# A change to a kernel

A Trainium2 kernel in raw Bass. Each change is traced through the code before it is run; then its result is given, and at the end why.

## The inputs

From the reference program:

~~~python
kernel_name = 'mk_gnn_ffn_d1_gnn_r32_d85fd0'
~~~

The reference program's inputs, by name, type and shape:

~~~text
x: float32 [625, 512]
src: int32 [10625]
dst: int32 [10625]
edge_type_8: int32 [10625]
L0_gnn_W_self: float32 [512, 512]
L0_gnn_b_self: float32 [512]
L0_gnn_W_rel: float32 [16, 512, 512]
L0_gnn_b_rel: float32 [16, 512]
L0_ffn_router_w: float32 [16, 512]
L0_ffn_gate_w: float32 [16, 512, 1024]
L0_ffn_up_w: float32 [16, 512, 1024]
L0_ffn_down_w: float32 [16, 1024, 512]
~~~

## The kernel

This version passes the check below. Parts that the changes do not touch are left out, as marked.

~~~python
from contextlib import ExitStack
import concourse.bass as bass
from concourse import mybir
F32 = mybir.dt.float32
F32R = mybir.dt.float32r
F16 = mybir.dt.float16
I32 = mybir.dt.int32
U32 = mybir.dt.uint32
ALU = mybir.AluOpType
ACT = mybir.ActivationFunctionType
AX = mybir.AxisListType
P = 128
N, D = 625, 512
TP, T = 125, 5
KC = D // P
R = 8
E = 10625
EP, EC = 125, 85
# ... lines 19 to 22 left out
IN_DIR = [sum(T * c for d, _, _, c in SPANS if d == way) for way in range(2)]
# ... lines 24 to 26 left out
HOT, HOT_SETS = 5, 3
LISTS = ((1, 5.5), (18, 2.5))
# ... lines 29 to 34 left out
NX, F = 16, 1024
SLOTS = T * P
FC = F // P
MAXOV = (2 * N - NX) // P
TILES = NX + MAXOV
LISTED = TILES + 1
FIXED = 1
AHEAD = 8
GROUPS = NX + FIXED
MAIN = 112
LN_EPS = 1e-5
def build(nc, x, src, dst, edge_type, w_self, b_self, w_rel, b_rel, router_w, gate_w, up_w, down_w, out):
    ctx = ExitStack()
    with ctx:
        def sb(name, shape, dt, c=ctx):
            return c.enter_context(nc.sbuf_tensor(name, shape, dt))
        def ps(name, shape, dt, c):
            return c.enter_context(nc.psum_tensor(name, shape, dt))
# ... lines 53 to 59 stand in the diff
        xn_whole = sb("xn_whole", [P, T, D], F32)
        xn = xn_whole[0:TP]
        logits = sb("logits", [TP, T, NX], F32)
# ... lines 63 to 66 left out
        before = sb("before", [TP, TP], F16)
        ones16 = sb("ones16", [TP, TP], F16)
        slot_iota = sb("slot_iota", [TP, P], F16)
# ... lines 70 to 75 stand in the diff
        x_loaded, edge_loaded, small_loaded = sem("x_loaded"), sem("edge_loaded"), sem("small_loaded")
        first_w_loaded, carry_loaded, xt_ready = sem("first_w_loaded"), sem("carry_loaded"), sem("xt_ready")
        bias_loaded, bias_hi, bias_ready = sem("bias_loaded"), sem("bias_hi"), sem("bias_ready")
        var_ready, root_ready, scale_ready, ln_ready = sem("var_ready"), sem("root_ready"), sem("scale_ready"), sem("ln_ready")
        tr_full, tr_hi = sem("tr_full"), sem("tr_hi")
        hot_ready, totals_full, totals_ready = sem("hot_ready"), sem("totals_full"), sem("totals_ready")
        ranks_full, ranks_taken, counts_full = sem("ranks_full"), sem("ranks_taken"), sem("counts_full")
        gathered = [sem(f"gathered{i}") for i in range(ROWS)]
        steps = sem("steps")
# ... lines 85 to 96 left out
        spare_cleared = sem("spare_cleared")
        ln2_stored, gap_ready, exp_ready = sem("ln2_stored"), sem("gap_ready"), sem("exp_ready")
        mask_ready, rank_full, places_ready = sem("mask_ready"), sem("rank_full"), sem("places_ready")
        slots_full, slots_ready, list_ready = sem("slots_full"), sem("slots_ready"), sem("list_ready")
# ... lines 101 to 106 left out
        token_rows_ready, rows_seen, tokens_loaded = sem("token_rows_ready"), sem("rows_seen"), sem("tokens_loaded")
        xt_full, xt_hi_ready, xt_lo_ready = sem("xt_full"), sem("xt_hi_ready"), sem("xt_lo_ready")
        silu_ready, hid_ready = sem("silu_ready"), sem("hid_ready")
        ht_full, ht_hi_ready, ht_lo_ready = sem("ht_full"), sem("ht_hi_ready"), sem("ht_lo_ready")
        y_copied, y_added, all_added = sem("y_copied"), sem("y_added"), sem("all_added")
# ... lines 112 to 117 stand in the diff
            instruction.then_inc(chain[name], 1)
            engine.wait_ge(chain[name], steps_done[name])
        with ExitStack() as g:
# ... lines 121 to 142 left out
            with ExitStack() as f:
# ... lines 144 to 153 left out
                shift = sb("shift", [TP, T], F32, f)
# ... lines 155 to 157 left out
                totals = sb("totals", [EC, BUCKETS], F16, f)
# ... lines 159 to 165 stand in the diff
                p_ranks = ps("p_ranks", [P, 3, 512], F32, f)
# ... lines 167 to 175 left out
                def _(sp):
# ... lines 177 to 186 left out
                    for t in range(T):
                        sp.dma_start(carry[:, t], b_self.rearrange("(a d) -> a d", a=1).to_broadcast([TP, D])).then_inc(carry_loaded, 16)
                    sp.dma_start(router_t[:], router_w.rearrange("(c p) e -> p c e", p=P)).then_inc(small_loaded, 16)
# ... lines 190 to 199 stand in the diff
                @block.gpsimd
                def _(pool):
                    q = nc.gpsimd
                    q.memset(bias_f[:], 0.0).then_inc(edge_consts, 1)
                    q.iota(iota_i[:], [[1, P]], base=0, channel_multiplier=0).then_inc(consts_ready, 1)
# ... lines 205 to 227 left out
                    q.tensor_copy(seg_iota[:], iota_i[:, 1:1 + TP])
# ... lines 229 to 234 stand in the diff
                    q.tensor_copy(tile_iota[:], iota_i[0:1, 0:LISTED])
# ... lines 236 to 294 left out
                    def ranks(k):
                        d, n, past = PARTS_OF[k]
                        dve.wait_ge(ranks_full, k + 1)
                        into = rank_part[:] if k == 2 else place_in[:, d]
                        v.tensor_reduce(into, p_ranks[0:EP, 0:past - n, 0:T * EC].rearrange("p n (b c) -> p c n b", b=T),
                                        AX.XY, ALU.max).then_inc(ranks_taken, 1)
# ... lines 301 to 367 left out
                    def ranks(k):
                        _, n, past = PARTS_OF[k]
                        if k:
                            pe.wait_ge(ranks_taken, k)
                        for s in range(n, past):
                            in_span = bucket_hot[:, T * s:T * (s + 1)].rearrange("p b c -> p (b c)")
                            m.matmul(p_ranks[0:EP, s - n, 0:T * EC], before[:], in_span, start=True, stop=False)
                            m.matmul(p_ranks[0:EP, s - n, 0:T * EC], big16[:], in_span, start=False, stop=False)
                            for b in range(T):
                                i = m.matmul(p_ranks[0:EP, s - n, b * EC:(b + 1) * EC],
                                             totals[:, T * s + b:T * s + b + 1].to_broadcast([EC, EP]), before[0:EC, 0:EC],
                                             start=False, stop=(b == T - 1))
                        i.then_inc(ranks_full, 1)
# ... lines 381 to 680 left out
        with ExitStack() as g:
            stage = {"g": stage_gate[:], "u": sb("stage_up", [P, KC, F], F32, g)[:],
                     "d": sb("stage_down", [P, FC, D], F32, g)[:]}
# ... lines 684 to 690 stand in the diff
            share = sb("share", [P, LISTED], F32, g)
            xs_hi = sb("xs_hi", [P, KC, P], F32R, g)
            xs_lo = sb("xs_lo", [P, KC, P], F32R, g)
            silu = sb("silu", [P, F], F32, g)
            hid = sb("hid", [P, F], F32, g)
            gate_ahead = sb("gate_ahead", [P, 2 * F], F32, g)
# ... lines 697 to 701 left out
            picked = sb("picked", [TP, 2, T, NX], F32, g)
            rest_whole = sb("rest_whole", [P, T, NX], F32, g)
            rest = rest_whole[0:TP]
            spare = rest_whole[:].rearrange("p t e -> p (t e)")
# ... lines 706 to 730 stand in the diff
            tile_column = sb("tile_column", [1, LISTED], I32, g)
            later_tiles = sb("later_tiles", [1, 1], I32, g)
# ... lines 733 to 735 left out
            def half(ap, k, i):
# ... lines 737 to 744 left out
            with ExitStack() as f:
                p_gate = ps("p_gate", [P, F], F32, f)
                p_up = ps("p_up", [P, F], F32, f)
                p_ht = ps("p_ht", [P, F], F32, f)
                p_x = ps("p_x", [P, 512], F32, f)
                p_y = ps("p_y", [P, 512], F32, f)
# ... lines 751 to 756 stand in the diff
                    def load(k, e, i):
                        sp.dma_start(half(stage[k], k, i), w_piece(k, e, i)).then_inc(loaded[k][i], 16)
# ... lines 759 to 765 stand in the diff
                        for i in range(2):
                            sp.wait_ge(split_lo[k], 2 * e - 1 + i)
                            load(k, expert, i)
# ... lines 769 to 776 stand in the diff
                    for part in (slice(0, MAIN), slice(MAIN, TP)):
# ... lines 778 to 783 stand in the diff
                            sp.wait_ge(split_lo[k], 2 * e - 1 + i)
                            sp.sem_inc(split_seen, 1)
# ... lines 786 to 797 left out
                        reload_or_keep("u", e + 2)
# ... lines 799 to 804 stand in the diff
                        next_tiles(e)
# ... lines 806 to 808 left out
                    expert = listed(AHEAD + 1)
# ... lines 810 to 821 left out
                def _(pool):
                    q = nc.gpsimd
                    def gather(e):
                        pool.wait_ge(token_rows_ready, e)
# ... lines 826 to 846 stand in the diff
                    pool.sem_inc(all_added, 1)
# ... lines 848 to 860 stand in the diff
                        dve.wait_ge(done["u"], e + 1)
                        for i in range(2):
                            dve.wait_ge(silu_ready, 2 * e + i + 1)
                            v.tensor_tensor(hid[:, i * 512:(i + 1) * 512], silu[:, i * 512:(i + 1) * 512], p_up[:, i * 512:(i + 1) * 512],
                                            ALU.mult).then_inc(hid_ready, 1)
                    def h_low(e):
                        for i in range(2):
                            dve.wait_ge(ht_hi_ready, 2 * e + i + 1)
# ... lines 869 to 874 stand in the diff
                    for c in range(2):
                        src_logits = logits[:] if c == 0 else rest
                        link("dve", dve, v.tensor_reduce(best[:, c], src_logits, AX.X, ALU.max))
                        link("dve", dve, v.tensor_tensor(cand[:], src_logits, wide(best[:, c]), ALU.not_equal))
                        link("dve", dve, v.scalar_tensor_tensor(cand[:], cand[:], float(NX), iota, ALU.mult, ALU.add))
# ... lines 880 to 957 stand in the diff
                        x_low(e)
# ... lines 959 to 962 left out
                    def body(e, nth):
# ... lines 964 to 967 left out
                        next_inputs(e + 1)
# ... lines 969 to 985 stand in the diff
# ... lines 986 to 993 left out
                def _(act):
                    s = nc.scalar
                    def high(k, e, i, past=False):
                        if is_ahead(k, e):
                            act.wait_ge(ahead_loaded[i], 16)
                        elif k == "g" and past:
                            act.wait_ge(loaded[k][i], 16 * e)
                        else:
                            act.wait_ge(loaded[k][i], 16 * e + 16)
                        s.copy(half(w_hi[k][:], k, i), staged(k, e, i)).then_inc(split_hi[k], 1)
# ... lines 1004 to 1016 stand in the diff
                        if not (isinstance(e, int) and e == 0):
                            act.wait_ge(hid_ready, 2 * e)
                        for i in range(2):
                            s.activation(silu[:, i * 512:(i + 1) * 512], p_gate[:, i * 512:(i + 1) * 512], ACT.Silu).then_inc(silu_ready, 1)
# ... lines 1021 to 1024 left out
                    def y_copy(e, first):
                        column = listed(tile_column, e, T * NX - 1)
# ... lines 1027 to 1029 left out
                        s.copy(rows_of_out[:], slot_rows[:, 1, bass.ds(column, 1)])
# ... lines 1031 to 1054 stand in the diff
                        high("u", e, 1)
                    def body(e, nth, past=False):
                        h_high(e - 1)
                        if nth != 1:
                            y_copy(e - 2, nth == 2)
                            high("d", e - 1, 0)
# ... lines 1061 to 1066 stand in the diff
                    high("d", 0, 1)
# ... lines 1068 to 1073 stand in the diff
                    body(AHEAD - 1, None)
# ... lines 1075 to 1085 left out
                    y_copy(n - 1, False)
# ... lines 1087 to 1111 stand in the diff
                                                 start=(c == 0 and x_part is xs_hi and w_part is w_hi),
                                                 stop=(c == KC - 1 and x_part is xs_lo))
                        i.then_inc(done[k], 1)
                    def turn_tokens(e):
                        pe.wait_ge(tokens_loaded, 16 * e)
# ... lines 1117 to 1125 left out
                    def down(e, first, last=False):
# ... lines 1127 to 1130 left out
                        for c in range(FC):
# ... lines 1132 to 1134 left out
                            m.matmul(p_y[:], hs_hi[:, c], hi[:, c], start=(c == 0), stop=False)
# ... lines 1136 to 1158 stand in the diff
                    with pe.Fori(2, n - 1) as e:
# ... lines 1160 to 1182 left out
~~~

## The check

Each version is built for the chip and then run in the instruction-level simulator with its race detector on. The run must end, and the outputs must be finite and agree with the reference within bounds. A version can fail by a data race, a semaphore race, a deadlock, NaN or inf, wrong values, a read of memory that it has not written, or a refusal by the build. The simulator fills memory that was never written with NaN and refuses most reads of bytes that still belong to an earlier tile.

## Change 1, to the kernel above

~~~diff
--- before.py
+++ after.py
@@ -53,7 +53,8 @@
         def sem(name):
             return ctx.enter_context(nc.semaphore(name))
         h_dram = nc.dram_tensor("h_dram", [1 + 2 * R * N, D], F32).ap()
-        token_dram = nc.dram_tensor("token_dram", [N + 1, D + NX], F32).ap()
+        token_dram = nc.dram_tensor("token_dram", [N + 1, D], F32).ap()
+        share_dram = nc.dram_tensor("share_dram", [N + 1, NX], F32).ap()
         ident = sb("ident", [P, P], F32)
         ones = sb("ones", [P, P], F32)
         x2 = sb("x2", [TP, T, D], F32)
@@ -70,6 +71,7 @@
         expert_iota = sb("expert_iota", [TP, NX], F32)
         tile_iota = sb("tile_iota", [1, LISTED], F32)
         token_id = sb("token_id", [TP, T], F32)
+        token_id16 = sb("token_id16", [TP, T], F16)
         spare_row = sb("spare_row", [P, 1], F32)
         chain = {e: sem(f"{e}_chain") for e in ("dve", "act", "pool")}
         consts_ready, edge_consts = sem("consts_ready"), sem("edge_consts")
@@ -112,6 +114,10 @@
         x2_stored, out_rows_ready = sem("x2_stored"), sem("out_rows_ready")
         shares_ready, shares_stored = sem("shares_ready"), sem("shares_stored")
         first_hot_ready, first_shares_full = sem("first_hot_ready"), sem("first_shares_full")
+        early_mask_ready, early_rank_full, second_hot_ready = sem("early_mask_ready"), sem("early_rank_full"), sem("second_hot_ready")
+        second_rows_full, rank_ready = sem("second_rows_full"), sem("rank_ready")
+        groups_ready, list_counted = sem("groups_ready"), sem("list_counted")
+        second_share_loaded, shares_loaded = sem("second_share_loaded"), sem("shares_loaded")
         steps_done = {"dve": 0, "act": 0, "pool": 0}
         def link(name, engine, instruction):
             steps_done[name] += 1
@@ -159,7 +165,7 @@
                 crow = sb("crow", [1, BUCKETS], F32, f)
                 per_block = sb("per_block", [1, 2, BUCKETS], F32, f)
                 bias_f = sb("bias_f", [P, D], F32, f)
-                zero_rows = sb("zero_rows", [P, D + NX], F32, f)
+                zero_rows = sb("zero_rows", [P, D], F32, f)
                 token_id_i = sb("token_id_i", [TP, T], I32, f)
                 spare_row_i = sb("spare_row_i", [P, 1], I32, f)
                 p_t = ps("p_t", [P, 2, 512], F32, f)
@@ -190,10 +196,11 @@
                     sp.wait_ge(route_consts, 1)
                     sp.dma_start(out[N:N + P, :], zero_rows[:, 0:D]).then_inc(spare_cleared, 16)
                     sp.dma_start(token_dram[0:1, :], zero_rows[0:1]).then_inc(spare_cleared, 16)
+                    sp.dma_start(share_dram[0:1, :], zero_rows[0:1, 0:NX]).then_inc(spare_cleared, 16)
                     sp.dma_start(h_dram[0:1, :], zero_rows[0:1, 0:D]).then_inc(spare_cleared, 16)
                     for i in range(2):
                         sp.dma_start(stage_gate[:, 2 * i:2 * i + 2], gate_w[0][i]).then_inc(loaded["g"][i], 16)
-                    sp.wait_ge(spare_cleared, 48)
+                    sp.wait_ge(spare_cleared, 64)
                     sp.wait_ge(small_loaded, 16)
                     sp.wait_ge(carry_loaded, 16 * T)
                     sp.wait_ge(first_w_loaded, 16)
@@ -229,6 +236,7 @@
                     q.iota(token_id_i[:], [[TP, T]], base=1, channel_multiplier=1)
                     link("pool", pool, q.iota(spare_row_i[:], [[0, 1]], base=N + 1, channel_multiplier=1))
                     q.tensor_copy(token_id[:], token_id_i[:])
+                    q.tensor_copy(token_id16[:], token_id_i[:])
                     q.tensor_copy(spare_row[:], spare_row_i[:])
                     q.tensor_copy(expert_iota[:], iota_i[0:TP, 0:NX])
                     q.tensor_copy(slot_iota[:], iota_i[0:TP, 0:P])
@@ -684,7 +692,10 @@
             shape = {"g": [P, KC, F], "u": [P, KC, F], "d": [P, FC, D]}
             w_hi = {k: sb(f"{k}_hi_sb", shape[k], F32R, g) for k in "gud"}
             w_lo = {k: sb(f"{k}_lo_sb", shape[k], F32R, g) for k in "gud"}
-            tokens = sb("tokens", [P, D + NX], F32, g)
+            tokens = sb("tokens", [P, D], F32, g)
+            share_rows = sb("share_rows", [P, NX], F32, g)
+            second_share_rows = sb("second_share_rows", [P, NX], F32, g)
+            rows_of_second = sb("rows_of_second", [P, 1], I32, g)
             slot_rows = sb("slot_rows", [P, 2, T * NX], F32, g)
             rows_of_tokens = sb("rows_of_tokens", [P, 1], I32, g)
             rows_of_out = sb("rows_of_out", [P, 1], I32, g)
@@ -706,25 +717,31 @@
             cand = sb("cand", [TP, T, NX], F32, g)
             hot = sb("hot", [TP, 2, T, NX], F32, g)
             mask = sb("mask", [TP, T + 1, NX], F16, g)
-            slot_hot = silu[0:TP].bitcast(F16)[:, 0:2 * T * P].rearrange("p (c n) -> p c n", c=2 * T)
+            slot_hot = gate_ahead[0:TP, 960:1600].bitcast(F16).rearrange("p (c n) -> p c n", c=2 * T)
             named = sb("named", [TP, 2, T, NX], F32, g)
             tag = sb("tag", [TP, 2 * T, T, NX], F16, g)
             best = sb("best", [TP, 2, T], F32, g)
             choice = sb("choice", [TP, 2, T], F32, g)
             rank = sb("rank", [TP, T + 1, NX], F32, g)
-            shares = picked
+            shares = gate_ahead[0:TP, 1760:1920].rearrange("p (c t e) -> p c t e", c=2, t=T)
             place = sb("place", [TP, 2, T], F32, g)
             nth_tile = sb("nth_tile", [TP, 2, T], F32, g)
             step = sb("step", [TP, 2, T], F32, g)
-            first_place = sb("first_place", [TP, T], F32, g)
+            above = gate_ahead[0:TP, 1600:1760].rearrange("p (c t e) -> p c t e", c=2, t=T)
+            n_above = sb("n_above", [TP, 2, T], F32, g)
+            early_mask = sb("early_mask", [TP, 2, T], F16, g)
+            early_place = sb("early_place", [TP, 2, T], F32, g)
+            more = sb("more", [TP, NX], F32, g)
+            in_nth = sb("in_nth", [TP, T, 2 * T], F32, g)
             first_hot = gate_ahead[0:TP, 0:T * P].rearrange("p (t n) -> p t n", t=T)
+            second_hot = gate_ahead[0:TP, T * P:2 * T * P].bitcast(F16)[:, 0:T * P].rearrange("p (t n) -> p t n", t=T)
             weight = sb("weight", [TP, 2, T], F32, g)
             gap = sb("gap", [TP, T], F32, g)
             idle = sb("idle", [TP, T], F32, g)
             extra = sb("extra", [TP, NX], F32, g)
             in_group = sb("in_group", [TP, GROUPS], F32, g)
             upto = sb("upto", [TP, 2, GROUPS], F32, g)
-            le = hid[0:1, 0:2 * LISTED * GROUPS].rearrange("p (a i g) -> p a i g", a=2, i=LISTED)
+            le = xn_whole[0:1].rearrange("p t d -> p (t d)")[:, 0:2 * LISTED * GROUPS].rearrange("p (a i g) -> p a i g", a=2, i=LISTED)
             list_f = sb("list_f", [1, 4, LISTED], F32, g)
             tile_kept = sb("tile_kept", [1, LISTED], I32, g)
             tile_expert = sb("tile_expert", [1, LISTED], I32, g)
@@ -751,6 +768,9 @@
                 p_rank = p_ht[0:TP, 0:(T + 1) * NX].rearrange("p (t e) -> p t e", t=T + 1)
                 p_slots = p_ht[:, 512:512 + T * NX]
                 p_shares = p_y[:, 0:1]
+                p_early = p_y[0:TP, 0:2 * T].rearrange("p (e t) -> p e t", e=2)
+                p_second_rows = p_ht[:, 640:641]
+                p_first = [a[:, 0:2 * P] for a in (p_x, p_y)]
                 block = f.enter_context(nc.Block())
                 @block.sync
                 def _(sp):
@@ -759,7 +779,7 @@
                     token_rows = token_dram[1:N + 1].rearrange("(t p) d -> p t d", p=TP)
                     out_rows = out[0:N].rearrange("(t p) d -> p t d", p=TP)
                     for part in (slice(0, MAIN), slice(MAIN, TP)):
-                        sp.dma_start(token_rows[part, :, 0:D], xn[part]).then_inc(ln2_stored, 16)
+                        sp.dma_start(token_rows[part], xn[part]).then_inc(ln2_stored, 16)
                     load("u", 0, 0)
                     load("u", 0, 1)
                     def reload(k, e, expert):
@@ -769,8 +789,6 @@
                     def listed(e):
                         return sp.value_load(tile_expert[0:1, bass.ds(e, 1)], min_val=0, max_val=NX - 1)
                     reload("g", 1, 1)
-                    sp.wait_ge(shares_ready, 1)
-                    sp.dma_start(token_rows[:, :, D:D + NX], shares[:, 0]).then_inc(shares_stored, 16)
                     load("d", 0, 0)
                     load("d", 0, 1)
                     reload("u", 1, 1)
@@ -778,6 +796,8 @@
                         sp.dma_start(out_rows[part], x2[part]).then_inc(x2_stored, 16)
                     sp.wait_ge(list_ready, 1)
                     n = sp.value_load(later_tiles[:], min_val=0, max_val=MAXOV) + NX
+                    sp.wait_ge(shares_ready, 1)
+                    sp.dma_start(share_dram[1:N + 1].rearrange("(t p) e -> p t e", p=TP), shares[:, 0]).then_inc(shares_stored, 16)
                     def reload_or_keep(k, e):
                         expert, kept = listed(e), sp.value_load(tile_kept[0:1, bass.ds(e, 1)], min_val=0, max_val=1)
                         for i in range(2):
@@ -799,6 +819,7 @@
                     expert = listed(AHEAD)
                     sp.wait_ge(ln2_stored, 32)
                     sp.wait_ge(first_shares_full, 1)
+                    sp.wait_ge(shares_stored, 16)
                     for i in range(2):
                         sp.dma_start(ahead[i], w_piece("g", expert, i)).then_inc(ahead_loaded[i], 16)
                     with sp.Fori(2, AHEAD - 2) as e:
@@ -826,21 +847,96 @@
                         pool.sem_inc(rows_seen, 1)
                         q.indirect_dma_start(tokens[:], None, token_dram, bass.IndirectOffsetOnAxis(ap=rows_of_tokens[:].bitcast(U32), axis=0)
                                              ).then_inc(tokens_loaded, 16)
+                    def gather_shares(e):
+                        q.indirect_dma_start(share_rows[:], None, share_dram, bass.IndirectOffsetOnAxis(ap=rows_of_tokens[:].bitcast(U32), axis=0)
+                                             ).then_inc(shares_loaded, 16)
                     def add_rows(e):
                         pool.wait_ge(y_copied, e + 1)
                         pool.sem_inc(rows_seen, 1)
                         q.indirect_dma_start(out, bass.IndirectOffsetOnAxis(ap=rows_of_out[:].bitcast(U32), axis=0), y_sb[:], None,
                                              compute_op=ALU.add).then_inc(y_added, 16)
+                    q.memset(mask[:, T], 0.0)
+                    iota = expert_iota[:].unsqueeze(1).to_broadcast([TP, T, NX])
+                    def wide(a):
+                        return a.unsqueeze(2).to_broadcast([TP, T, NX])
+                    pool.wait_ge(mask_ready, 1)
+                    q.tensor_tensor(gap[:], best[:, 1], best[:, 0], ALU.subtract).then_inc(gap_ready, 1)
+                    for c in range(2):
+                        q.tensor_tensor(named[:, c], hot[:, c], wide(token_id[:]), ALU.mult)
                     pool.wait_ge(ln2_stored, 32)
+                    pool.wait_ge(token_rows_ready, 1)
+                    pool.sem_inc(rows_seen, 1)
+                    q.indirect_dma_start(tokens[:], None, token_dram, bass.IndirectOffsetOnAxis(ap=rows_of_second[:].bitcast(U32), axis=0)
+                                         ).then_inc(tokens_loaded, 16)
+                    pool.wait_ge(rank_ready, 1)
+                    n_tok, n_extra, cum = rank[:, T], extra[:], upto
+                    q.memset(in_group[:, 0:FIXED], 1.0)
+                    link("pool", pool, q.tensor_scalar(n_extra, n_tok, float(P), None, ALU.is_gt))
+                    for k in range(2, T):
+                        link("pool", pool, q.tensor_scalar(more[:], n_tok, float(k * P), None, ALU.is_gt))
+                        link("pool", pool, q.tensor_tensor(n_extra, n_extra, more[:], ALU.add))
+                    q.tensor_scalar(in_group[:, FIXED:NX], n_extra[:, FIXED:NX], 1.0, None, ALU.add)
+                    link("pool", pool, q.tensor_copy(in_group[:, NX:GROUPS], n_extra[:, 0:FIXED]))
+                    link("pool", pool, q.tensor_copy(cum[:, 0], in_group[:]))
+                    shifts = (1, 2, 4, 8, 16)
+                    for k, shift in enumerate(shifts):
+                        a, b = cum[:, k % 2], cum[:, (k + 1) % 2]
+                        q.tensor_copy(b[:, 0:shift], a[:, 0:shift])
+                        link("pool", pool, q.tensor_tensor(b[:, shift:GROUPS], a[:, shift:GROUPS], a[:, 0:GROUPS - shift], ALU.add))
+                    pool.sem_inc(groups_ready, 1)
+                    end = cum[:, len(shifts) % 2]
+                    group, begin, within, beyond = [list_f[:, k] for k in range(4)]
+                    for c in range(2):
+                        i = q.tensor_tensor(picked[:, c], hot[:, c], rank[:, 0:T], ALU.mult)
+                    link("pool", pool, i)
+                    for half in (8, 4, 2):
+                        link("pool", pool, q.tensor_tensor(picked[:, :, :, 0:half], picked[:, :, :, 0:half], picked[:, :, :, half:2 * half], ALU.add))
+                    link("pool", pool, q.tensor_tensor(place[:], picked[:, :, :, 0], picked[:, :, :, 1], ALU.add))
+                    link("pool", pool, q.tensor_scalar(nth_tile[:], place[:], float(P), None, ALU.is_ge))
+                    for k in range(2, T):
+                        link("pool", pool, q.tensor_scalar(step[:], place[:], float(k * P), None, ALU.is_ge))
+                        link("pool", pool, q.tensor_tensor(nth_tile[:], nth_tile[:], step[:], ALU.add))
+                    link("pool", pool, q.tensor_scalar(step[:], nth_tile[:], -float(P), None, ALU.mult))
+                    link("pool", pool, q.tensor_tensor(step[:], step[:], place[:], ALU.add))
+                    nths, names = nth_tile[:].rearrange("p c t -> p (c t)"), named[:].rearrange("p c t e -> p (c t) e")
+                    steps = step[:].rearrange("p c t -> p (c t)")
+                    for c in range(2 * T):
+                        q.tensor_scalar(slot_hot[:, c], slot_iota[:], steps[:, c:c + 1], None, ALU.is_equal)
+                    for j in range(T):
+                        link("pool", pool, q.tensor_scalar(in_nth[:, j], nths, float(j), None, ALU.is_equal))
+                        i = q.tensor_tensor(tag[:, :, j], in_nth[:, j].unsqueeze(2).to_broadcast([TP, 2 * T, NX]), names, ALU.mult)
+                    i.then_inc(places_ready, 1)
+                    pool.wait_ge(list_counted, 1)
+                    q.tensor_scalar(beyond, group, float(NX), None, ALU.is_ge)
+                    link("pool", pool, q.tensor_tensor(within, tile_iota[:], begin, ALU.subtract))
+                    q.tensor_scalar(tile_kept[:], within, 0.0, None, ALU.is_gt)
+                    link("pool", pool, q.tensor_scalar(begin, beyond, -float(NX), None, ALU.mult))
+                    link("pool", pool, q.tensor_tensor(group, group, begin, ALU.add))
+                    link("pool", pool, q.tensor_tensor(within, within, beyond, ALU.add))
+                    link("pool", pool, q.tensor_scalar(within, within, float(T - 1), None, ALU.min))
+                    q.tensor_copy(tile_expert[:], group)
+                    link("pool", pool, q.tensor_scalar(within, within, float(NX), None, ALU.mult))
+                    link("pool", pool, q.tensor_tensor(begin, within, group, ALU.add))
+                    q.tensor_copy(tile_column[:], begin)
+                    q.tensor_scalar(later_tiles[:], end[0:1, GROUPS - 1:GROUPS], float(NX), None, ALU.subtract).then_inc(list_ready, 1)
+                    pool.wait_ge(slots_ready, 1)
+                    link("pool", pool, q.tensor_scalar(spare[:], slot_rows[:, 0], 0.0, spare_row[:, 0:1], ALU.is_equal, ALU.mult))
+                    link("pool", pool, q.tensor_scalar(slot_rows[:, 1], slot_rows[:, 0], -1.0, None, ALU.add))
+                    q.tensor_tensor(slot_rows[:, 1], slot_rows[:, 1], spare[:], ALU.add).then_inc(out_rows_ready, 1)
+                    gather(2)
                     pool.wait_ge(shares_stored, 16)
-                    for e in range(1, 4):
-                        gather(e)
+                    q.indirect_dma_start(second_share_rows[:], None, share_dram, bass.IndirectOffsetOnAxis(ap=rows_of_second[:].bitcast(U32), axis=0)
+                                         ).then_inc(second_share_loaded, 16)
+                    gather_shares(2)
+                    gather(3)
+                    gather_shares(3)
+                    pool.wait_ge(list_ready, 1)
                     pool.wait_ge(x2_stored, 32)
-                    pool.wait_ge(list_ready, 1)
                     n = pool.value_load(later_tiles[:], min_val=0, max_val=MAXOV) + NX
                     with pool.Fori(4, n) as e:
                         add_rows(e - 4)
                         gather(e)
+                        gather_shares(e)
                     for k in range(4, 0, -1):
                         add_rows(n - k)
                     pool.wait_ge(y_added, 16 * n)
@@ -848,13 +944,16 @@
                 @block.vector
                 def _(dve):
                     v = nc.vector
-                    v.memset(mask[:, T], 0.0)
                     def low(k, e, i):
                         dve.wait_ge(split_hi[k], 2 * e + i + 1)
                         v.tensor_tensor(half(w_lo[k][:], k, i), staged(k, e, i), half(w_hi[k][:], k, i).bitcast(F32),
                                         ALU.subtract).then_inc(split_lo[k], 1)
+                    def first_x_low(h):
+                        dve.wait_ge(xt_hi_ready, h + 1)
+                        v.tensor_tensor(xs_lo[:, 2 * h:2 * h + 2].rearrange("p c n -> p (c n)"), p_first[h],
+                                        xs_hi[:, 2 * h:2 * h + 2].rearrange("p c n -> p (c n)").bitcast(F32), ALU.subtract).then_inc(xt_lo_ready, 1)
                     def x_low(e):
-                        dve.wait_ge(xt_hi_ready, e + 1)
+                        dve.wait_ge(xt_hi_ready, e + 2)
                         v.tensor_tensor(xs_lo[:].rearrange("p c n -> p (c n)"), p_x[:], xs_hi[:].rearrange("p c n -> p (c n)").bitcast(F32),
                                         ALU.subtract).then_inc(xt_lo_ready, 1)
                     def hidden(e):
@@ -869,6 +968,24 @@
                             v.tensor_tensor(hs_lo[:, 4 * i:4 * i + 4].rearrange("p c n -> p (c n)"), p_ht[:, i * 512:(i + 1) * 512],
                                             hs_hi[:, 4 * i:4 * i + 4].rearrange("p c n -> p (c n)").bitcast(F32),
                                             ALU.subtract).then_inc(ht_lo_ready, 1)
+                    first_two = logits[:, :, 0:2].rearrange("p t e -> p e t")
+                    link("dve", dve, v.tensor_tensor(above, logits[:].unsqueeze(1).to_broadcast([TP, 2, T, NX]),
+                                                     first_two.unsqueeze(3).to_broadcast([TP, 2, T, NX]), ALU.is_gt))
+                    link("dve", dve, v.tensor_tensor(above[:, 1, :, 0], logits[:, :, 0], logits[:, :, 1], ALU.is_ge))
+                    link("dve", dve, v.tensor_reduce(n_above[:], above, AX.X, ALU.add))
+                    v.tensor_scalar(early_mask[:], n_above[:], 2.0, None, ALU.is_lt).then_inc(early_mask_ready, 1)
+                    dve.wait_ge(early_rank_full, 1)
+                    dve.wait_ge(early_mask_ready, 1)
+                    link("dve", dve, v.scalar_tensor_tensor(early_place[:], p_early, 1.0, early_mask[:], ALU.add, ALU.mult))
+                    for t in range(T):
+                        i = v.tensor_scalar(first_hot[:, t], slot_iota[:], 1.0, early_place[:, 0, t:t + 1], ALU.add, ALU.is_equal)
+                    i.then_inc(first_hot_ready, 1)
+                    for t in range(T):
+                        i = v.tensor_scalar(second_hot[:, t], slot_iota[:], 1.0, early_place[:, 1, t:t + 1], ALU.add, ALU.is_equal)
+                    i.then_inc(second_hot_ready, 1)
+                    low("g", 0, 0)
+                    first_x_low(0)
+                    low("g", 0, 1)
                     iota = expert_iota[:].unsqueeze(1).to_broadcast([TP, T, NX])
                     def wide(a):
                         return a.unsqueeze(2).to_broadcast([TP, T, NX])
@@ -880,78 +997,11 @@
                         link("dve", dve, v.tensor_reduce(choice[:, c], cand[:], AX.X, ALU.min))
                         link("dve", dve, v.tensor_tensor(hot[:, c], iota, wide(choice[:, c]), ALU.is_equal))
                         if c == 0:
+                            first_x_low(1)
                             link("dve", dve, v.scalar_tensor_tensor(rest, hot[:, 0], -3.0e38, logits[:], ALU.mult, ALU.add))
                     v.tensor_tensor(mask[:, 0:T], hot[:, 0], hot[:, 1], ALU.add).then_inc(mask_ready, 1)
-                    v.tensor_tensor(gap[:], best[:, 1], best[:, 0], ALU.subtract).then_inc(gap_ready, 1)
-                    for c in range(2):
-                        v.tensor_tensor(named[:, c], hot[:, c], wide(token_id[:]), ALU.mult)
-                    dve.wait_ge(rank_full, 1)
-                    link("dve", dve, v.tensor_copy(rank[:], p_rank))
-                    dve.wait_ge(mask_ready, 1)
-                    link("dve", dve, v.scalar_tensor_tensor(first_place[:], rank[:, 0:T, 0], 1.0, mask[:, 0:T, 0], ALU.add, ALU.mult))
-                    for t in range(T):
-                        i = v.tensor_scalar(first_hot[:, t], slot_iota[:], 1.0, first_place[:, t:t + 1], ALU.add, ALU.is_equal)
-                    i.then_inc(first_hot_ready, 1)
-                    low("g", 0, 0)
-                    for c in range(2):
-                        i = v.tensor_tensor(picked[:, c], hot[:, c], rank[:, 0:T], ALU.mult)
-                    link("dve", dve, i)
-                    link("dve", dve, v.tensor_reduce(place[:], picked[:], AX.X, ALU.add))
-                    link("dve", dve, v.tensor_scalar(nth_tile[:], place[:], float(P), None, ALU.is_ge))
-                    for k in range(2, T):
-                        link("dve", dve, v.scalar_tensor_tensor(nth_tile[:], place[:], float(k * P), nth_tile[:], ALU.is_ge, ALU.add))
-                    link("dve", dve, v.scalar_tensor_tensor(step[:], nth_tile[:], -float(P), place[:], ALU.mult, ALU.add))
-                    nths, names = nth_tile[:].rearrange("p c t -> p (c t)"), named[:].rearrange("p c t e -> p (c t) e")
-                    steps = step[:].rearrange("p c t -> p (c t)")
-                    for c in range(2 * T):
-                        v.tensor_scalar(slot_hot[:, c], slot_iota[:], steps[:, c:c + 1], None, ALU.is_equal)
-                    for j in range(T):
-                        i = v.scalar_tensor_tensor(tag[:, :, j], nths.unsqueeze(2).to_broadcast([TP, 2 * T, NX]), float(j), names,
-                                                   ALU.is_equal, ALU.mult)
-                    i.then_inc(places_ready, 1)
-                    x_low(0)
-                    low("g", 0, 1)
-                    dve.wait_ge(exp_ready, 1)
-                    link("dve", dve, v.tensor_scalar(best[:, 0], gap[:], 1.0, None, ALU.add))
-                    link("dve", dve, v.reciprocal(weight[:, 0], best[:, 0]))
-                    link("dve", dve, v.tensor_tensor(weight[:, 1], weight[:, 0], gap[:], ALU.mult))
-                    for c in range(2):
-                        i = v.tensor_tensor(shares[:, c], hot[:, c], wide(weight[:, c]), ALU.mult)
-                    link("dve", dve, i)
-                    v.tensor_tensor(shares[:, 0], shares[:, 0], shares[:, 1], ALU.add).then_inc(shares_ready, 1)
                     low("u", 0, 0)
                     low("u", 0, 1)
-                    n_tok, n_extra, cum = rank[:, T], extra[:], upto
-                    v.memset(in_group[:, 0:FIXED], 1.0)
-                    link("dve", dve, v.tensor_scalar(n_extra, n_tok, float(P), None, ALU.is_gt))
-                    for k in range(2, T):
-                        link("dve", dve, v.scalar_tensor_tensor(n_extra, n_tok, float(k * P), n_extra, ALU.is_gt, ALU.add))
-                    v.tensor_scalar(in_group[:, FIXED:NX], n_extra[:, FIXED:NX], 1.0, None, ALU.add)
-                    link("dve", dve, v.tensor_copy(in_group[:, NX:GROUPS], n_extra[:, 0:FIXED]))
-                    link("dve", dve, v.tensor_copy(cum[:, 0], in_group[:]))
-                    shifts = (1, 2, 4, 8, 16)
-                    for k, shift in enumerate(shifts):
-                        a, b = cum[:, k % 2], cum[:, (k + 1) % 2]
-                        v.tensor_copy(b[:, 0:shift], a[:, 0:shift])
-                        link("dve", dve, v.tensor_tensor(b[:, shift:GROUPS], a[:, shift:GROUPS], a[:, 0:GROUPS - shift], ALU.add))
-                    end = cum[:, len(shifts) % 2]
-                    ends = end[0:1].unsqueeze(1).to_broadcast([1, LISTED, GROUPS])
-                    nth = tile_iota[:].unsqueeze(2).to_broadcast([1, LISTED, GROUPS])
-                    group, begin, within, beyond = [list_f[:, k] for k in range(4)]
-                    link("dve", dve, v.tensor_tensor(le[:, 0], ends, nth, ALU.is_le))
-                    link("dve", dve, v.tensor_tensor(le[:, 1], le[:, 0], ends, ALU.mult))
-                    v.tensor_reduce(group, le[:, 0], AX.X, ALU.add)
-                    link("dve", dve, v.tensor_reduce(begin, le[:, 1], AX.X, ALU.max))
-                    v.tensor_scalar(beyond, group, float(NX), None, ALU.is_ge)
-                    link("dve", dve, v.tensor_tensor(within, tile_iota[:], begin, ALU.subtract))
-                    v.tensor_scalar(tile_kept[:], within, 0.0, None, ALU.is_gt)
-                    link("dve", dve, v.scalar_tensor_tensor(group, beyond, -float(NX), group, ALU.mult, ALU.add))
-                    link("dve", dve, v.tensor_tensor(within, within, beyond, ALU.add))
-                    link("dve", dve, v.tensor_scalar(within, within, float(T - 1), None, ALU.min))
-                    v.tensor_copy(tile_expert[:], group)
-                    v.scalar_tensor_tensor(tile_column[:], within, float(NX), group, ALU.mult, ALU.add)
-                    v.tensor_scalar(later_tiles[:], end[0:1, GROUPS - 1:GROUPS], float(NX), None, ALU.subtract).then_inc(list_ready, 1)
-                    dve.wait_ge(list_ready, 1)
                     def next_inputs(e):
                         low("g", e, 0)
                         low("g", e, 1)
@@ -969,17 +1019,35 @@
                         hidden(e)
                         low("u", e + 1, 0)
                         low("u", e + 1, 1)
-                    n = dve.value_load(later_tiles[:], min_val=0, max_val=MAXOV) + NX
-                    next_inputs(1)
+                    low("g", 1, 0)
+                    low("g", 1, 1)
                     hidden(0)
+                    x_low(1)
+                    dve.wait_ge(groups_ready, 1)
+                    cum = upto
+                    end = cum[:, len(range(5)) % 2]
+                    ends = end[0:1].unsqueeze(1).to_broadcast([1, LISTED, GROUPS])
+                    nth = tile_iota[:].unsqueeze(2).to_broadcast([1, LISTED, GROUPS])
+                    group, begin, within, beyond = [list_f[:, k] for k in range(4)]
+                    link("dve", dve, v.tensor_tensor(le[:, 0], ends, nth, ALU.is_le))
+                    link("dve", dve, v.tensor_tensor(le[:, 1], le[:, 0], ends, ALU.mult))
+                    v.tensor_reduce(group, le[:, 0], AX.X, ALU.add)
+                    v.tensor_reduce(begin, le[:, 1], AX.X, ALU.max).then_inc(list_counted, 1)
+                    dve.wait_ge(exp_ready, 1)
+                    link("dve", dve, v.tensor_scalar(best[:, 0], gap[:], 1.0, None, ALU.add))
+                    link("dve", dve, v.reciprocal(weight[:, 0], best[:, 0]))
+                    link("dve", dve, v.tensor_tensor(weight[:, 1], weight[:, 0], gap[:], ALU.mult))
+                    for c in range(2):
+                        i = v.tensor_tensor(shares[:, c], hot[:, c], wide(weight[:, c]), ALU.mult)
+                    link("dve", dve, i)
+                    v.tensor_tensor(shares[:, 0], shares[:, 0], shares[:, 1], ALU.add).then_inc(shares_ready, 1)
                     low("u", 1, 0)
                     low("u", 1, 1)
                     low("d", 0, 0)
                     low("d", 0, 1)
-                    dve.wait_ge(slots_ready, 1)
-                    link("dve", dve, v.tensor_scalar(spare[:], slot_rows[:, 0], 0.0, spare_row[:, 0:1], ALU.is_equal, ALU.mult))
-                    v.scalar_tensor_tensor(slot_rows[:, 1], slot_rows[:, 0], -1.0, spare[:], ALU.add, ALU.add).then_inc(out_rows_ready, 1)
                     body(1, 1)
+                    dve.wait_ge(list_ready, 1)
+                    n = dve.value_load(later_tiles[:], min_val=0, max_val=MAXOV) + NX
                     with dve.Fori(2, AHEAD - 1) as e:
                         body(e, None)
                     body(AHEAD - 1, None)
@@ -1004,13 +1072,17 @@
                     def listed(a, e, most):
                         return e if isinstance(e, int) and e <= FIXED else act.value_load(a[0:1, bass.ds(e, 1)], min_val=0, max_val=most)
                     def x_high(e):
-                        act.wait_ge(xt_full, e + 1)
-                        if isinstance(e, int) and e == 0:
+                        act.wait_ge(xt_full, e + 2)
+                        if isinstance(e, int) and e == 1:
                             s.copy(xs_hi[:].rearrange("p c n -> p (c n)"), p_x[:]).then_inc(xt_hi_ready, 1)
                             return
-                        expert, column = listed(tile_expert, e, NX - 1), listed(tile_column, e + 1, T * NX - 1)
-                        s.copy(share[:, bass.ds(e, 1)], tokens[:, bass.ds(expert + D, 1)])
+                        expert = listed(tile_expert, e, NX - 1)
                         s.copy(xs_hi[:].rearrange("p c n -> p (c n)"), p_x[:]).then_inc(xt_hi_ready, 1)
+                        act.wait_ge(shares_loaded, 16 * e - 16)
+                        s.copy(share[:, bass.ds(e, 1)], share_rows[:, bass.ds(expert, 1)])
+                        next_rows(e)
+                    def next_rows(e):
+                        column = listed(tile_column, e + 1, T * NX - 1)
                         s.copy(rows_of_tokens[:], slot_rows[:, 0, bass.ds(column, 1)]).then_inc(token_rows_ready, 1)
                     def silus(e):
                         act.wait_ge(done["g"], e + 1)
@@ -1031,24 +1103,24 @@
                         s.activation(y_sb[:], p_y[:], ACT.Copy, scale=share[:, bass.ds(e, 1)]).then_inc(y_copied, 1)
                     high("g", 0, 0)
                     high("g", 0, 1)
+                    for h in range(2):
+                        act.wait_ge(xt_full, h + 1)
+                        s.copy(xs_hi[:, 2 * h:2 * h + 2].rearrange("p c n -> p (c n)"), p_first[h]).then_inc(xt_hi_ready, 1)
+                    act.wait_ge(second_rows_full, 1)
+                    s.copy(rows_of_second[:], p_second_rows).then_inc(token_rows_ready, 1)
+                    high("u", 0, 0)
+                    act.wait_ge(rank_full, 1)
+                    s.copy(rank[:], p_rank).then_inc(rank_ready, 1)
+                    high("u", 0, 1)
                     act.wait_ge(gap_ready, 1)
                     s.activation(gap[:], gap[:], ACT.Exp).then_inc(exp_ready, 1)
                     act.wait_ge(exp_ready, 1)
                     s.activation(idle[:], gap[:], ACT.Silu)
-                    x_high(0)
-                    high("u", 0, 0)
-                    high("u", 0, 1)
-                    act.wait_ge(slots_full, 1)
-                    s.copy(rows_of_tokens[:], p_slots[:, 1:2]).then_inc(token_rows_ready, 1)
-                    s.copy(slot_rows[:, 0], p_slots).then_inc(slots_ready, 1)
-                    act.wait_ge(slots_ready, 1)
                     def next_inputs(e, past=False):
                         act.wait_ge(done["g"], e)
                         high("g", e, 0, past)
                         high("g", e, 1, past)
                         silus(e - 1)
-                        if isinstance(e, int) and e == 1:
-                            act.wait_ge(list_ready, 1)
                         x_high(e)
                         act.wait_ge(done["u"], e)
                         high("u", e, 0)
@@ -1061,6 +1133,11 @@
                             high("d", e - 1, 1)
                         next_inputs(e + 1, past)
                     next_inputs(1)
+                    act.wait_ge(slots_full, 1)
+                    s.copy(slot_rows[:, 0], p_slots).then_inc(slots_ready, 1)
+                    act.wait_ge(slots_ready, 1)
+                    act.wait_ge(list_ready, 1)
+                    next_rows(1)
                     act.wait_ge(first_shares_full, 1)
                     s.copy(share[:, 0:1], p_shares)
                     high("d", 0, 0)
@@ -1068,6 +1145,8 @@
                     n = act.value_load(later_tiles[:], min_val=0, max_val=MAXOV) + NX
                     body(1, 1)
                     act.wait_ge(out_rows_ready, 1)
+                    act.wait_ge(second_share_loaded, 16)
+                    s.copy(share[:, 1:2], second_share_rows[:, 1:2])
                     body(2, 2)
                     with act.Fori(3, AHEAD - 1) as e:
                         body(e, None)
@@ -1087,25 +1166,36 @@
                 @block.tensor
                 def _(pe):
                     m = nc.tensor
-                    pe.wait_ge(mask_ready, 1)
-                    m.matmul(p_rank, before[:], mask[:], start=True, stop=False)
-                    for k in range(1, T + 1):
-                        i = m.matmul(p_rank[:, k:T + 1], ones16[:], mask[:, 0:T + 1 - k], start=False, stop=(k == T))
-                    i.then_inc(rank_full, 1)
+                    pe.wait_ge(early_mask_ready, 1)
+                    m.matmul(p_y[0:TP, 0:2 * T], before[:], early_mask[:].rearrange("p e t -> p (e t)"), start=True, stop=False)
+                    for k in range(1, T):
+                        i = m.matmul(p_early[:, :, k:T], ones16[:], early_mask[:, :, 0:T - k], start=False, stop=(k == T - 1))
+                    i.then_inc(early_rank_full, 1)
                     pe.wait_ge(first_hot_ready, 1)
                     for c in range(KC):
                         for t in range(T):
-                            i = m.matmul(p_x[:, c * P:(c + 1) * P], xn[:, t, c * P:(c + 1) * P], first_hot[:, t],
+                            i = m.matmul(p_first[c // 2][:, c % 2 * P:(c % 2 + 1) * P], xn[:, t, c * P:(c + 1) * P], first_hot[:, t],
                                          start=(t == 0), stop=(t == T - 1))
-                    i.then_inc(xt_full, 1)
-                    pe.wait_ge(places_ready, 1)
-                    for c in range(2 * T):
-                        i = m.matmul(p_slots, slot_hot[:, c], tag[:, c].rearrange("p j e -> p (j e)"), start=(c == 0), stop=(c == 2 * T - 1))
-                    i.then_inc(slots_full, 1)
+                        if c % 2:
+                            i.then_inc(xt_full, 1)
+                    pe.wait_ge(second_hot_ready, 1)
+                    for t in range(T):
+                        i = m.matmul(p_second_rows, second_hot[:, t], token_id16[:, t:t + 1], start=(t == 0), stop=(t == T - 1))
+                    i.then_inc(second_rows_full, 1)
+                    def ranks():
+                        pe.wait_ge(mask_ready, 1)
+                        m.matmul(p_rank, before[:], mask[:], start=True, stop=False)
+                        for k in range(1, T + 1):
+                            i = m.matmul(p_rank[:, k:T + 1], ones16[:], mask[:, 0:T + 1 - k], start=False, stop=(k == T))
+                        i.then_inc(rank_full, 1)
                     def wide_product(k, e, into):
                         for c in range(KC):
                             if c % 2 == 0:
                                 pe.wait_ge(split_lo[k], 2 * e + c // 2 + 1)
+                                if k == "g" and isinstance(e, int) and e == 0:
+                                    pe.wait_ge(xt_lo_ready, c // 2 + 1)
+                                    if c:
+                                        ranks()
                             for x_part, w_part in ((xs_hi, w_hi), (xs_hi, w_lo), (xs_lo, w_hi)):
                                 for h in range(2):
                                     i = m.matmul(into[:, h * 512:(h + 1) * 512], x_part[:, c], w_part[k][:, c, h * 512:(h + 1) * 512],
@@ -1136,23 +1226,29 @@
                             m.matmul(p_y[:], hs_hi[:, c], lo[:, c], start=False, stop=False)
                             i = m.matmul(p_y[:], hs_lo[:, c], hi[:, c], start=False, stop=(c == FC - 1))
                         i.then_inc(done["d"], 1)
+                    def first_shares():
+                        pe.wait_ge(shares_ready, 1)
+                        for t in range(T):
+                            i = m.matmul(p_shares, first_hot[:, t], shares[:, 0, t, 0:1], start=(t == 0), stop=(t == T - 1))
+                        i.then_inc(first_shares_full, 1)
                     def body(e, nth, last):
                         turn_hidden(e - 1)
                         pe.wait_ge(silu_ready, 2 * e)
-                        pe.wait_ge(xt_lo_ready, e + 1)
+                        pe.wait_ge(xt_lo_ready, e + 2)
                         wide_product("g", e, p_gate)
+                        if nth == 1:
+                            first_shares()
                         wide_product("u", e, p_up)
                         if not last:
                             turn_tokens(e + 1)
                         down(e - 1, nth == 1)
-                    pe.wait_ge(xt_lo_ready, 1)
                     wide_product("g", 0, p_gate)
                     wide_product("u", 0, p_up)
                     turn_tokens(1)
-                    pe.wait_ge(shares_ready, 1)
-                    for t in range(T):
-                        i = m.matmul(p_shares, first_hot[:, t], shares[:, 0, t, 0:1], start=(t == 0), stop=(t == T - 1))
-                    i.then_inc(first_shares_full, 1)
+                    pe.wait_ge(places_ready, 1)
+                    for c in range(2 * T):
+                        i = m.matmul(p_slots, slot_hot[:, c], tag[:, c].rearrange("p j e -> p (j e)"), start=(c == 0), stop=(c == 2 * T - 1))
+                    i.then_inc(slots_full, 1)
                     body(1, 1, False)
                     pe.wait_ge(list_ready, 1)
                     n = pe.value_load(later_tiles[:], min_val=0, max_val=MAXOV) + NX
~~~

### Trace

1. The hunks, in order.
 - DRAM: `token_dram` narrows to D; new `share_dram` [N+1, NX].
 - Setup block: `token_id16`, nine semaphores, `zero_rows` narrowed, one more spare clear (total 64).
 - SBUF: `tokens` narrowed; `share_rows`, `second_share_rows`, `rows_of_second`, `n_above`, `early_mask`, `early_place`, `more` and `in_nth` added. `slot_hot`, `above`, `shares` and `second_hot` are views of `gate_ahead`; `le` becomes a view of `xn_whole`.
 - PSUM: `p_early` and `p_first[1]` in `p_y`, `p_second_rows` in column 640 of `p_ht`.
 - SP: share store moved after `list_ready`, extra wait before the ahead loads.
 - Pool: `memset(mask[:, T])`, gap, named, group counts, places, list, out rows, share gathers.
 - DVE: early mask, early one-hots, split `first_x_low`; much moved to Pool.
 - ACT: half copies, rank copy, second rows; slot copy moved after `next_inputs(1)`.
 - PE: early rank, halved first turn, second rows, `ranks()` inside the first gate product, `first_shares` in body(1), slots after `turn_tokens(1)`.

2. Spare clear: four DMAs of 16 give 64, and the wait is 64. `share_dram[0:1]` is fed from `zero_rows[0:1, 0:NX]`, inside width 512. Closed.

3. Views of `gate_ahead`, 2048 fp32 columns. `first_hot` takes 0:640. `second_hot` takes 640 fp16 values from column 640, so 640:960. `slot_hot` takes 960:1600, which is 1280 fp16 = 10*128. `above` takes 1600:1760 = 2*5*16, `shares` 1760:1920. None overlap. The ahead DMAs wait for `first_shares_full` and `shares_stored` 16. PE issues the slot matmuls before `first_shares`, and the Trainium skill (TensorE: Matmul & The Clock Gate) says matmuls complete in program order, so `slot_hot` has been read. Closed by those two waits.

4. `le`: MAXOV = 1234//128 = 9, LISTED = 26, GROUPS = 17, and 2*26*17 = 884 of 2560 columns. It overwrites `xn` on partition 0. Readers of `xn` are the ln2 stores and the first-token matmuls. DVE writes after `groups_ready`, which Pool gives after `pool.wait_ge(ln2_stored, 32)`; DVE itself passed `first_x_low(1)`, which follows `xt_full` 2. Both readers are finished.

5. Early mask: for expert 0, `n_above` counts strictly larger logits; for expert 1, entry 0 uses `is_ge`, so ties go to the lower expert. Below 2 means chosen. `early_place` is (rank+1)*mask and matches `slot_iota + 1`. Token ids up to 625 are exact in fp16. The values are right for tiles 0 and 1, each of whose first 128 places is a nonnegative slot.

6. PSUM of `p_y`: DVE reads `p_early` before it gives `first_hot_ready`, and PE writes `p_first[1]` after that wait. ACT and DVE read `p_first` before DVE reaches `shares_ready`, and `first_shares` writes column 0 after it. Closed.

7. Semaphore counts. `xt_full`: 1 and 2 from the two halves, then `turn_tokens(1)` gives 3, and `x_high(1)` waits 3. `x_low(1)` waits `xt_hi_ready` 3. `token_rows_ready`: 1 from `rows_of_second`, 2 from `next_rows(1)`, and `gather(2)` waits 2. `shares_loaded` for e=2 waits 16, one gather in flight per step because `gather_shares(3)` follows `token_rows_ready` 3, given after that wait. The counts agree.

8. Pool moves. `picked` is folded 16 to 8, 4, 2 and then into `place`, each linked. The repeated compares become `tensor_scalar` plus `tensor_tensor`. No PSUM operand appears on Pool: `rank` is the SBUF copy made by ACT. The Pool local `half` shadows the helper only in that function, which does not call it. The list order is kept: `begin` is overwritten only after `within` has been linked. Closed by the links.

9. Question: who writes `mask[:, T]` before PE reads it, and what orders the two? The old line `v.memset(mask[:, T], 0.0)` stood on DVE ahead of the instruction that gives `mask_ready`, so the DVE semaphore covered it. Now the writer is Pool: `q.memset(mask[:, T], 0.0)`, with no `then_inc` and no link. The reader is `m.matmul(p_rank, before[:], mask[:], start=True, stop=False)`, all six blocks including block T.

10. PE waits up to that read: `early_mask_ready`, `first_hot_ready`, `second_hot_ready` (DVE); `split_lo["g"]` 1 and 2, `xt_lo_ready` 1 and 2 (DVE); `mask_ready` (DVE). Behind them, DVE waits on `early_rank_full` (PE), `split_hi` and `xt_hi_ready` (ACT). ACT waits on `loaded["g"]` and `xt_full`; `loaded["g"]` for expert 0 was issued by SP in the earlier block. None comes from Pool in this block.

11. Pool's first increment here is `gap_ready`, issued after it waits for `mask_ready`. ACT consumes it only after `act.wait_ge(rank_full, 1)`, so it is downstream of the PE read. `rows_seen` comes later still. The memset therefore has no path to the matmul. Normally it runs early and the values are right, but nothing orders write and read on any schedule. The overview page of the Trainium skill says engines are parallel and synchronise only by semaphores. This is an unordered SBUF write/read pair.

12. Second place: ACT now reads `p_slots` with `s.copy(slot_rows[:, 0], p_slots)` after `next_inputs(1)`, hence after `silus(0)`. Formerly that copy preceded `silus(0)`, so `hid_ready` implied it. PE goes from the slot matmuls to `turn_hidden(0)` in body(1), which writes the same `p_ht` bank. No printed wait on `slots_ready` stands in between. The waits of `turn_hidden` are left out, so this one stays a possible second race.

13. Deadlock: Pool's list needs `list_counted`, DVE gives it after `hidden(0)` and `x_low(1)`; these need ACT's `next_inputs(1)`, which no longer waits for `list_ready`. PE's slots need `places_ready`, which Pool gives before it waits for `list_counted`. `first_shares` needs DVE's `shares_ready`, after `exp_ready`, which ACT gives before `next_inputs(1)`. No cycle found.

14. Ranking: the moved `mask[:, T]` memset is unordered with the `ranks()` matmul in every schedule, and comes first; the `p_slots` read against `turn_hidden(0)` is a possible second. Values, counts and views otherwise hold. The forecast is that the race detector reports a data race.

Verdict before the run: it fails with a data race (chance of passing: 8 in 100).

### Result

The version failed with a data race.

~~~text
RaceCondition: Single-core race (core 0)
READ(mask) without proper synchronization with prior op WRITE(mask) which is Pool instruction #233, but this READ is only synchronized with Pool instructions through #232.
Prior Instruction I-7161 :  PL Memset out=[dt.float16@mask_set+80:[[96, 125], [1, 16]]] mode=Const constant=0 
Current Instruction I-8357 :  PE Matmult wait:S[mask_ready]>=1 out=[dt.float32@p_ht_set:[[1024, 125], [1, 96]]] in=[dt.float16@mask_set:[[96, 125], [1, 96]], dt.float16@before_set:[[125, 125], [1, 125]]] start_tensor_calc=True stop_tensor_calc=False tile_size=(128, 128) tile_position=(0, 0) 
~~~

## Trying a fix

Steps 9 to 11 found it: the WRITE is Pool instruction #233, the `mask[:, T]` memset, and I-8357 is the first `p_rank` matmul, whose `mask_ready` comes from DVE. The memset belongs on DVE. Step 12's `p_slots` read likely also needs a `slots_ready` wait on PE.

~~~diff
--- before.py
+++ after.py
@@ -856,5 +856,4 @@
                         q.indirect_dma_start(out, bass.IndirectOffsetOnAxis(ap=rows_of_out[:].bitcast(U32), axis=0), y_sb[:], None,
                                              compute_op=ALU.add).then_inc(y_added, 16)
-                    q.memset(mask[:, T], 0.0)
                     iota = expert_iota[:].unsqueeze(1).to_broadcast([TP, T, NX])
                     def wide(a):
@@ -969,4 +968,5 @@
                                             hs_hi[:, 4 * i:4 * i + 4].rearrange("p c n -> p (c n)").bitcast(F32),
                                             ALU.subtract).then_inc(ht_lo_ready, 1)
+                    v.memset(mask[:, T], 0.0)
                     first_two = logits[:, :, 0:2].rearrange("p t e -> p e t")
                     link("dve", dve, v.tensor_tensor(above, logits[:].unsqueeze(1).to_broadcast([TP, 2, T, NX]),
@@ -1250,4 +1250,5 @@
                         i = m.matmul(p_slots, slot_hot[:, c], tag[:, c].rearrange("p j e -> p (j e)"), start=(c == 0), stop=(c == 2 * T - 1))
                     i.then_inc(slots_full, 1)
+                    pe.wait_ge(slots_ready, 1)
                     body(1, 1, False)
                     pe.wait_ge(list_ready, 1)
~~~

The memset again precedes the DVE add that gives `mask_ready`, so PE's wait covers both writes. The new PE wait keeps `turn_hidden(0)` off `p_ht` until ACT has copied `p_slots`. ACT needs only products 0, `turn_tokens(1)` and `slots_full` from PE for that copy, all issued earlier, so no printed cycle arises. Another race among the many moved lines remains possible, but the counts look consistent. Chance of passing: 82 in 100.

The patched version passed the check.

The run confirms, in the simulator and not on a chip, that both hunks together build and run clean. The memset hunk cures the reported race and gives up that line's move to Pool; an increment on the Pool memset itself with a PE wait in `ranks()` would keep it. The `slots_ready` wait guessed at left-out lines, was not tested alone, and holds PE's `body(1, 1, False)` until ACT's slot copy. "ACT needs only products 0, `turn_tokens(1)` and `slots_full`" is false: ACT also waits for `xt_full` 1 and 2, `second_rows_full` and `rank_full`.

## Why change 1 failed

The deciding rule is in the Trainium skill's overview: engines run in parallel and synchronise only through semaphores. Before the change the memset stood on DVE, ahead of the instruction that gives `mask_ready`, so one wait covered both writes.

A chip could be harmed, though no chip was run: a late memset would let PE multiply stale fp16 bytes into block T, from which the tile counts are made.

The trace in hindsight. The forecast was right. Steps 9 to 11 decided it and hold: the writer changed engine, while PE's waits still led back to DVE, ACT and loads.

Step 12 rested on left-out waits of `turn_hidden` and was kept as possible. Neither run settles it: the first stopped at `mask`, and the patched version already had the `slots_ready` wait on PE. The absence of a cycle in step 13 agrees with the patched version ending its run, as do the counts in step 7.

To carry over. When an initialising compute write moves to another engine, list the semaphores that the reader waits on and check that one leads back, directly or through waits on other engines, to an increment that the new writer gives with that write or a later compute instruction, or behind a wait or drain that covers the write; here `mask_ready` still came from the old engine, and no printed wait behind it led back to the Pool memset.
